# A change to a kernel

A Trainium2 kernel in Tile for eight cores. Each change is traced through the code before it is run; then its result is given, and at the end why.

## The reference

~~~python
import numpy as np
import jax
import jax.numpy as jnp
def _softmax(x, axis=-1):
    return jax.nn.softmax(x, axis=axis)
def _gelu(x):
    return jax.nn.gelu(x, approximate=True)
def _silu(x):
    return jax.nn.silu(x)
def _sigmoid(x):
    return jax.nn.sigmoid(x)
def _layernorm(x, axis=-1, eps=1e-05):
    m = jnp.mean(x, axis=axis, keepdims=True)
    v = jnp.var(x, axis=axis, keepdims=True)
    return (x - m) / jnp.sqrt(v + eps)
def _scatter_add(tgt, idx, src, axis=0):
    return tgt.at[idx].add(src)
def _segment_sum(src, seg, n):
    return jax.ops.segment_sum(src, seg, n)
kernel_name = 'mk_seq_postln_d1_jaxref_r8_bfee4a'
def setup_float32(seed: int=0):
    np.random.seed(seed)
    _w = jnp.asarray
    def _L0_attn_setup():
        import jax, jax.numpy as jnp
        import numpy as np
        B, L, D, H = (2, 256, 128, 16)
        C = D // H
        SCALE = 1.0 / np.sqrt(D).astype(np.float32)
        key = jax.random.key(0)
        ks = jax.random.split(key, 5)
        return {'x': jax.random.normal(ks[0], (B, L, D), dtype=jnp.float32), 'w_qkv': jax.random.normal(ks[1], (3 * D, D), dtype=jnp.float32) * (1.0 / np.sqrt(D)), 'b_qkv': jax.random.normal(ks[2], (3 * D,), dtype=jnp.float32) * 0.02, 'w_o': jax.random.normal(ks[3], (D, D), dtype=jnp.float32) * (1.0 / np.sqrt(D)), 'b_o': jax.random.normal(ks[4], (D,), dtype=jnp.float32) * 0.02}
    _L0_attn_in = _L0_attn_setup()
    def _L0_ffn_setup():
        import jax, jax.numpy as jnp
        import numpy as np
        NUM_EXPERTS = 8
        N_EMBD = 128
        D_FF = 4 * N_EMBD
        B, S = (4, 256)
        key = jax.random.key(0)
        ks = jax.random.split(key, 6)
        x = jax.random.normal(ks[0], (B, S, N_EMBD), dtype=jnp.float32)
        gate_w = jax.random.normal(ks[1], (N_EMBD, NUM_EXPERTS), dtype=jnp.float32) * 0.02
        w1 = jax.random.normal(ks[2], (NUM_EXPERTS, N_EMBD, D_FF), dtype=jnp.float32) * 0.02
        b1 = jnp.zeros((NUM_EXPERTS, D_FF), dtype=jnp.float32)
        w2 = jax.random.normal(ks[3], (NUM_EXPERTS, D_FF, N_EMBD), dtype=jnp.float32) * 0.02
        b2 = jnp.zeros((NUM_EXPERTS, N_EMBD), dtype=jnp.float32)
        return {'x': x, 'gate_w': gate_w, 'w1': w1, 'b1': b1, 'w2': w2, 'b2': b2}
    _L0_ffn_in = _L0_ffn_setup()
    _d = {'L0_attn_x': _L0_attn_in['x'], 'L0_attn_w_qkv': _L0_attn_in['w_qkv'], 'L0_attn_b_qkv': _L0_attn_in['b_qkv'], 'L0_attn_w_o': _L0_attn_in['w_o'], 'L0_attn_b_o': _L0_attn_in['b_o'], 'L0_ffn_gate_w': _L0_ffn_in['gate_w'], 'L0_ffn_w1': _L0_ffn_in['w1'], 'L0_ffn_b1': _L0_ffn_in['b1'], 'L0_ffn_w2': _L0_ffn_in['w2'], 'L0_ffn_b2': _L0_ffn_in['b2']}
    _x0 = _d['L0_attn_x']
    _d['L0_attn_x'] = jax.random.normal(jax.random.fold_in(jax.random.key(0), 1), (8, 512, 128), dtype=_x0.dtype)
    del _x0
    return _d
def reference_float32(L0_attn_x, L0_attn_w_qkv, L0_attn_b_qkv, L0_attn_w_o, L0_attn_b_o, L0_ffn_gate_w, L0_ffn_w1, L0_ffn_b1, L0_ffn_w2, L0_ffn_b2):
    def _L0_attn_ref(x, w_qkv, b_qkv, w_o, b_o):
        import jax, jax.numpy as jnp
        import numpy as np
        B, L, D, H = (2, 256, 128, 16)
        C = D // H
        SCALE = 1.0 / np.sqrt(D).astype(np.float32)
        b, l, d = x.shape
        h, c = (H, d // H)
        qkv = jnp.einsum('bld,ed->ble', x, w_qkv) + b_qkv
        q, k, v = jnp.split(qkv, 3, axis=-1)
        q = q.reshape(b, l, h, c)
        k = k.reshape(b, l, h, c)
        v = v.reshape(b, l, h, c)
        attn = jax.nn.softmax(jnp.einsum('blhc,bmhc->bhlm', q, k) * SCALE, axis=-1)
        heads = jnp.einsum('bhlm,bmhc->blhc', attn, v).reshape(b, l, d)
        return jnp.einsum('bld,ed->ble', heads, w_o) + b_o + x
    def _L0_ffn_ref(x, gate_w, w1, b1, w2, b2):
        import jax, jax.numpy as jnp
        import numpy as np
        NUM_EXPERTS = 8
        N_EMBD = 128
        D_FF = 4 * N_EMBD
        B, S = (4, 256)
        Bb, Ss, D = x.shape
        x_flat = x.reshape(-1, D)
        router_logits = x_flat @ gate_w
        router_probs = jax.nn.softmax(router_logits, axis=-1)
        expert_idx = jnp.argmax(router_probs, axis=-1)
        expert_w = jnp.take_along_axis(router_probs, expert_idx[:, None], axis=1)[:, 0]
        out = jnp.zeros_like(x_flat)
        for e in range(NUM_EXPERTS):
            h = jax.nn.gelu(x_flat @ w1[e] + b1[e], approximate=False)
            y = h @ w2[e] + b2[e]
            sel = expert_idx == e
            out = out + jnp.where(sel, expert_w, 0.0)[:, None] * y
        return out.reshape(Bb, Ss, D)
    x = L0_attn_x
    x = _layernorm(x + _L0_attn_ref(x, L0_attn_w_qkv, L0_attn_b_qkv, L0_attn_w_o, L0_attn_b_o), axis=-1)
    x = _layernorm(x + _L0_ffn_ref(x, L0_ffn_gate_w, L0_ffn_w1, L0_ffn_b1, L0_ffn_w2, L0_ffn_b2), axis=-1)
    return x
_drawn_inputs = setup_float32
def setup_float32(seed=0):
    import zlib
    import numpy as np
    out = dict(_drawn_inputs(seed))
    spreads = {'L0_ffn_b1': (0.0, 0.8), 'L0_ffn_b2': (0.0, 0.477)}
    factors = {'L0_attn_b_qkv': 4.89,
     'L0_attn_b_o': 5.421,
     'L0_ffn_gate_w': 3.068,
     'L0_ffn_w1': 6.179,
     'L0_ffn_w2': 5.617}
    for name, (base, spread) in spreads.items():
        noise = np.random.default_rng([zlib.crc32(name.encode()), seed]).standard_normal(out[name].shape)
        drawn = base * np.exp(spread * noise) if base else spread * noise
        out[name] = jnp.asarray(drawn.astype(out[name].dtype))
    for name, factor in factors.items():
        out[name] = (out[name] * factor).astype(out[name].dtype)
    return out
def setup_inputs():
    return {k: jnp.asarray(v).astype(jnp.bfloat16) for k, v in setup_float32(0).items()}
def reference(**inputs):
    out = reference_float32(**{k: v.astype(jnp.float32) for k, v in inputs.items()})
    return jax.tree.map(lambda v: v.astype(jnp.bfloat16), out)
~~~

## The kernel

This version passes the check below. Parts that the changes do not touch are left out, as marked.

~~~python
import numpy as np
import concourse.bass as bass
import concourse.tile as tile
from concourse import mybir
from concourse.libnrt import get_dma_mask_from_physical, PhysicalAddress, ArmIdentity
BF = mybir.dt.bfloat16
F16 = mybir.dt.float16
F32 = mybir.dt.float32
I32 = mybir.dt.int32
U32 = mybir.dt.uint32
AF = mybir.ActivationFunctionType
OP = mybir.AluOpType
AX = mybir.AxisListType
ET = mybir.EngineType
# ... lines 15 to 17 left out
NS = 3
# ... lines 19 to 21 left out
def phys_of(arm, logical):
    for k in range(128):
        a = ArmIdentity(arm.node_id_4 * 128 + k, n=512 if arm.node_id_4 else 128)
        if a.logical == logical:
            return k
    raise AssertionError
def kernel(tc, ins, outs):
# ... lines 29 to 31 left out
    wqkv, bqkv = ins["L0_attn_w_qkv"], ins["L0_attn_b_qkv"]
    wo, bo = ins["L0_attn_w_o"], ins["L0_attn_b_o"]
    gw, w1, b1, w2, b2 = (ins["L0_ffn_" + k] for k in ("gate_w", "w1", "b1", "w2", "b2"))
    ar = np.arange(128)
    cf = np.zeros((128, 3 * 128 + 4 + 8 + 8), np.float32)
    cf[:, 0:128] = np.eye(128)
    cf[:, 128:256] = ar[:, None] < ar[None, :]
    cf[:, 256:384] = (ar[:, None] // 8) == (ar[None, :] // 8)
    for i in range(4):
        cf[:, 384 + i] = ((ar // 8) % 4 == i)
    for e in range(8):
        cf[:, 388 + e] = ar + CAP * e
        cf[0, 396 + e] = CAP * e
    cf_d = nc.inline_tensor(cf, name="constf")
    from contextlib import ExitStack
    with ExitStack() as st:
        P1 = st.enter_context(tc.tile_pool(name="p1", bufs=1))
        PW = st.enter_context(tc.tile_pool(name="pw", bufs=3))
        PP = st.enter_context(tc.tile_pool(name="pp", bufs=8))
        psS = st.enter_context(tc.tile_pool(name="psS", bufs=2, space=bass.MemoryType.PSUM))
        psN = st.enter_context(tc.tile_pool(name="psN", bufs=1, space=bass.MemoryType.PSUM))
        psM = st.enter_context(tc.tile_pool(name="psM", bufs=3, space=bass.MemoryType.PSUM))
        nc.scalar.preload_act_table_set("natural_log_exp_and_others")
        def T(shape, dt, name):
            return P1.tile(shape, dt, name=name)
        x_sb = T([128, 4, 128], BF, "x_sb")
        nc.sync.dma_start(out=x_sb[:], in_=x[0].rearrange("(p t) d -> p t d", p=128))
        wq_sb = T([128, 3, 128], BF, "wq_sb")
        nc.scalar.dma_start(out=wq_sb[:], in_=wqkv[:, :].rearrange("(t p) d -> p t d", p=128))
        bq_sb = T([128, 3], BF, "bq_sb")
        nc.sync.dma_start(out=bq_sb[:], in_=bqkv[:].rearrange("(t p) -> p t", p=128))
        cst = T([128, 404], F32, "cst")
        nc.sync.dma_start(out=cst[:], in_=cf_d[:, :])
        wo_sb = T([128, 128], BF, "wo_sb")
        nc.sync.dma_start(out=wo_sb[:], in_=wo[:, :])
        gw_sb = T([128, 8], BF, "gw_sb")
        nc.sync.dma_start(out=gw_sb[:], in_=gw[:, :])
        w1_sb = T([128, 8, 512], BF, "w1_sb")
# ... lines 70 to 76 stand in the diff
        iof = T([128, 128], F32, "iof")
        idb = T([128, 128], BF, "idb")
        z32 = T([128, 512], BF, "z32")
# ... lines 80 to 86 stand in the diff
        ones16 = T([128, 128], F16, "ones16")
# ... lines 88 to 95 stand in the diff
            for n, s in enumerate(srcs):
                nc.tensor.transpose(ps[:, n * 128:(n + 1) * 128], s, idb[:])
            copy(dst, ps[:, 0:128 * len(srcs)])
        xT = T([128, 512], BF, "xT")
        wT = T([128, 384], BF, "wT")
        qT = T([128, 512], BF, "qT")
        kT = T([128, 512], BF, "kT")
        kTm = T([128, 4, 512], BF, "kTm")
        def proj(k):
            ps = psM.tile([128, 512], F32, name="ps_q", tag="m")
            nc.tensor.matmul(ps[:], lhsT=wT[:, k * 128:(k + 1) * 128], rhs=xT[:], start=True, stop=True)
            return ps
        with tc.manual_schedule(engines={ET.Activation, ET.PE, ET.DVE, ET.Pool}):
            nc.gpsimd.iota(iof[:], pattern=[[1, 128]], base=0, channel_multiplier=-1, allow_small_or_imprecise_dtypes=True)
            nc.vector.memset(z32[:], 0.0)
            nc.vector.tensor_scalar(idb[:], iof[:], 0.0, None, op0=OP.is_equal)
            warm = psS.tile([128, 2, 512], F32, name="S")
# ... lines 113 to 125 stand in the diff
            nc.vector.memset(ones16[:], 1.0)
            nc.vector.memset(onr[:], 0.0)
            nc.vector.memset(onr[0:1, :], 1.0)
            nc.vector.memset(onr[32:33, :], 1.0)
            transp(xT[:], [x_sb[:, t, :] for t in range(4)], nc.vector.tensor_copy)
            transp(wT[:, 128:256], [wq_sb[:, 1, :]], nc.scalar.copy)
            transp(wT[:, 0:128], [wq_sb[:, 0, :]], nc.scalar.copy)
            psk = proj(1)
            psq = proj(0)
            nc.vector.tensor_scalar(kTm[:, 0, :], psk[:], bqf[:, 1:2], cst[:, 384:385], op0=OP.add, op1=OP.mult)
# ... lines 136 to 146 stand in the diff
                sl = slice(mc * 128, (mc + 1) * 128)
                nc.tensor.matmul(psv[:, sl], lhsT=xT[:, sl], rhs=wT[:, 256:384], start=True, stop=True)
            for i in range(4):
                src = psv[:].rearrange("p (m j c) -> p m j c", m=4, j=4)[:, :, :, 8 * i:8 * i + 8]
                dst = vz[:, i].rearrange("p m (j c) -> p m j c", j=4)[:, :, :, 8 * i:8 * i + 8]
                nc.vector.tensor_copy(dst, src)
                if i < 3:
                    nc.vector.tensor_scalar(kTm[:, i + 1, :], kT[:], cst[:, 385 + i:386 + i], None, op0=OP.mult)
        WG = T([128, 136], BF, "WG")
        WGl = T([128, 8], BF, "WGl")
        XG = T([128, 136], BF, "XG")
        brow = T([128, 136], BF, "brow")
        csn = T([128, 8], F32, "csn")
        trib = T([128, 128], BF, "trib")
        blkb = T([128, 128], BF, "blkb")
# ... lines 162 to 178 stand in the diff
            nc.gpsimd.iota(iota8[:], pattern=[[1, 8]], base=0, channel_multiplier=0, allow_small_or_imprecise_dtypes=True)
            nc.gpsimd.iota(iosl[:], pattern=[[1, 8 * CAP]], base=0, channel_multiplier=0, allow_small_or_imprecise_dtypes=True)
# ... lines 181 to 189 stand in the diff
            nc.tensor.matmul(psg[:, 0:8], lhsT=wo_sb[:], rhs=gw_sb[:], start=True, stop=True)
            nc.tensor.matmul(psg[:, 8:16], lhsT=onesb[:], rhs=gw_sb[:], start=True, stop=True)
            nc.vector.tensor_copy(WG[:, 128:136], psg[:, 0:8])
            nc.vector.tensor_tensor(WGl[:], psg[:, 0:8], WG[:, 128:136], op=OP.subtract)
            nc.vector.tensor_scalar(csn[:], psg[:, 8:16], -1.0, None, op0=OP.mult)
        def derived_b():
            psb = psM.tile([1, 136], F32, name="ps_br", tag="m")
            kw = dict(skip_group_check=True)
            nc.tensor.matmul(psb[:, 0:128], lhsT=bo_sb[:], rhs=idb[:], start=True, stop=False, **kw)
            nc.tensor.matmul(psb[:, 128:136], lhsT=bo_sb[:], rhs=gw_sb[:], start=False, stop=False, **kw)
            nc.tensor.matmul(psb[:, 128:136], lhsT=bq_sb[:, 2:3], rhs=WGl[:], start=False, stop=False, **kw)
            nc.tensor.matmul(psb[:], lhsT=bq_sb[:, 2:3], rhs=WG[:], start=False, stop=True, **kw)
            nc.vector.tensor_copy(brow[0:1, :], psb[:])
            nc.vector.tensor_tensor(brow[32:33, :], psb[:], brow[0:1, :], op=OP.subtract)
        def guard(n):
            ps = psM.tile([128, 512], F32, name="ps_bd", tag="m")
            nc.tensor.matmul(ps[:], lhsT=blkb[:], rhs=sq[:, n, :], start=True, stop=True)
            nc.vector.tensor_reduce(mm[:, n:n + 1], ps[:], axis=AX.X, op=OP.max)
            if n == 1:
                nc.vector.tensor_tensor(bd[:], mm[:, 0:1], mm[:, 1:2], op=OP.mult)
        def guard_flag():
            db = T([128, 128], BF, "db")
            nc.vector.tensor_scalar(db[:], idb[:], bd[:], None, op0=OP.mult)
            ps2 = psM.tile([128, 128], F32, name="ps_bd2", tag="m")
            nc.tensor.matmul(ps2[:], lhsT=onesb[:], rhs=db[:], start=True, stop=True)
            bm = T([128, 1], F32, "bm")
            nc.vector.tensor_reduce(bm[:], ps2[:], axis=AX.X, op=OP.max)
# ... lines 217 to 224 stand in the diff
        headsT = T([128, 512], BF, "headsT")
        x1 = T([128, 5, 128], F32, "x1")
        x1b = T([128, 5, 128], BF, "x1b")
        pw_ = T([128, 5], F32, "pw_")
        oh = T([128, 5, 8], BF, "oh")
        yo = T([128, 4, 128], BF, "yo")
        perm = T([128, NS, 8 * CAP], BF, "perm")
        posT = T([128, NS * 128], F16, "posT")
        def qk(u):
            c, i, jp = u // 8, (u // 2) % 4, u % 2
            S = psS.tile([128, 2, 512], F32, name="S")
            for mc in range(4):
                for hh in range(2):
                    r = slice(32 * (2 * jp + hh), 32 * (2 * jp + hh) + 32)
                    nc.tensor.matmul(S[:, hh, mc * 128:(mc + 1) * 128], lhsT=kTm[r, i, mc * 128:(mc + 1) * 128],
                                     rhs=qT[r, c * 128:(c + 1) * 128], start=True, stop=True,
                                     tile_position=(32 * (2 * jp + hh), 0))
            pt = PP.tile([128, 2, 512], BF, name="pt")
            nc.scalar.activation(pt[:], S[:], AF.Exp, scale=SCALE)
# ... lines 244 to 261 stand in the diff
                    r = slice(32 * j, 32 * j + 32)
                    nc.tensor.matmul(nd[r, 0:256], lhsT=z32[:, 0:32], rhs=z32[:, 0:256], start=False, stop=True,
                                     tile_position=(0, 32 * j), **kw)
        def norm_rc(nd, fast):
            rc = PW.tile([128, 128], F32, name="rc")
            if fast:
                lg = PW.tile([128, 128], F32, name="lg")
                nc.scalar.activation(lg[:], nd[:, 128:256], AF.Ln)
                nc.scalar.activation(rc[:], lg[:], AF.Exp, scale=-1.0)
            else:
                nc.vector.reciprocal(rc[:], nd[:, 128:256])
            return rc
        def norm_mul(t, nd, rc):
            nc.vector.tensor_tensor(headsT[:, t * 128:(t + 1) * 128], nd[:, 0:128], rc[:], op=OP.mult)
        def z_mm(t, xt=None, ht=None):
            sl = slice(t * 128, (t + 1) * 128)
            xt = xT[:, sl] if xt is None else xt
            ht = headsT[:, sl] if ht is None else ht
            pz = psM.tile([128, 136], F32, name="ps_z", tag="m")
            kw = dict(skip_group_check=True)
            nc.tensor.matmul(pz[:], lhsT=xt, rhs=XG[:], start=True, stop=False, **kw)
            nc.tensor.matmul(pz[:], lhsT=onr[:], rhs=brow[:], start=False, stop=False, **kw)
# ... lines 284 to 297 stand in the diff
            L = PW.tile([128, 8], F32, name="L")
            nc.vector.scalar_tensor_tensor(L[:], csn[:], mv[:, 0:1], pz[:, 128:136], op0=OP.mult, op1=OP.add)
            mx = PW.tile([128, 8], F32, name="mx")
            nc.vector.max(mx[:], L[:])
            ix = PW.tile([128, 8], U32, name="ix")
            nc.vector.max_index(ix[:], mx[:], L[:])
            ixf = PW.tile([128, 1], F32, name="ixf")
            nc.vector.tensor_copy(ixf[:], ix[:, 0:1])
            nc.vector.tensor_scalar(oh[:, t, :], iota8[:], ixf[:], None, op0=OP.is_equal)
            return L, mx
        def x1_out(t, pz, mv, rs, which):
            dst = x1b if which == 0 else x1
            nc.vector.tensor_scalar(dst[:, t, :], pz[:, 0:128], mv[:, 0:1], rs[:], op0=OP.subtract, op1=OP.mult)
        def prob_pow(L, mx, rs):
            Ls = PW.tile([128, 8], F32, name="Ls")
            nc.vector.tensor_scalar(Ls[:], L[:], mx[:, 0:1], rs[:], op0=OP.subtract, op1=OP.mult)
            ex = PW.tile([128, 8], F32, name="ex")
            nc.gpsimd.tensor_tensor(ex[:], ebase[:], Ls[:], op=OP.pow)
            return ex
        def prob_sum(t, ex):
            sm = PW.tile([128, 1], F32, name="sm")
            nc.vector.reduce_sum(sm[:], ex[:], axis=AX.X)
            nc.vector.reciprocal(pw_[:, t:t + 1], sm[:])
        def post_dve(t, pz):
            mv, rs = ln_stats(pz[:, 0:128])
            L, mx = onehot(t, pz, mv)
            x1_out(t, pz, mv, rs, 0)
            x1_out(t, pz, mv, rs, 1)
            return prob_pow(L, mx, rs)
        def rank_mm(t):
            pk = psM.tile([128, 8], F32, name="ps_k", tag="m")
            nc.tensor.matmul(pk[:], lhsT=onr[:], rhs=baser[:], start=True, stop=False)
            for tt in range(t):
                nc.tensor.matmul(pk[:], lhsT=onesb[:], rhs=oh[:, tt, :], start=False, stop=False)
            nc.tensor.matmul(pk[:], lhsT=trib[:], rhs=oh[:, t, :], start=False, stop=True)
            return pk
        def rank_dve(t, pk):
            jk = PW.tile([128, 8], F32, name="jk")
            pos = PW.tile([128, 1], F32, name="pos")
            nc.vector.scalar_tensor_tensor(jk[:], pk[:], 1.0, oh[:, t, :], op0=OP.mult, op1=OP.mult, accum_out=pos[:])
            nc.vector.tensor_scalar(perm[:, t, :], iosl[:], pos[:], None, op0=OP.is_equal)
            dp = PW.tile([128, 128], F16, name="dp")
            nc.vector.tensor_scalar(dp[:], id16[:], pos[:], None, op0=OP.mult)
            return dp
        def pos_bc(t, dp):
            pp = psM.tile([128, 128], F32, name="ps_p", tag="m")
            nc.tensor.matmul(pp[:], lhsT=ones16[:], rhs=dp[:], start=True, stop=True)
            sl = slice(t * 128, (t + 1) * 128)
            nc.vector.tensor_copy(posT[:, sl], pp[:])
        def build_permT(es):
            for e in es:
                nc.vector.tensor_scalar(permT[0:CAP, e, :], posT[0:CAP, :], cst[0:CAP, 388 + e:389 + e], None, op0=OP.is_equal)
        xs = T([128, 8 * CAP], BF, "xs")
        permT = T([128, 8, NS * 128], BF, "permT")
        H = 4 * CAP
        def gather_mm(h):
            ps = psM.tile([128, H], F32, name="ps_g", tag="m")
            for t in range(NS):
                nc.tensor.matmul(ps[:], lhsT=x1b[:, t, :], rhs=perm[:, t, h * H:(h + 1) * H],
                                 start=(t == 0), stop=(t == NS - 1))
            return ps
        def gather_ev(h, ps):
            nc.vector.tensor_scalar(xs[:, h * H:(h + 1) * H], ps[:], 1.0, None, op0=OP.add)
        def overflow():
            ps = psM.tile([128, 8], F32, name="ps_c", tag="m")
            for t in range(NS):
                nc.tensor.matmul(ps[:], lhsT=onesb[:], rhs=oh[:, t, :], start=(t == 0), stop=(t == NS - 1))
# ... lines 365 to 373 stand in the diff
            for k in range(2):
                e = 2 * e2 + k
                for c in range(4):
                    nc.tensor.matmul(S[:, k, c * CAP:(c + 1) * CAP], lhsT=w1p[:, e, c * 128:(c + 1) * 128],
                                     rhs=xs[:, e * CAP:(e + 1) * CAP], start=True, stop=True)
            nc.scalar.activation(hs[:, 2 * e2:2 * e2 + 2].rearrange("p a b c -> p a (b c)"), S[:, :, 0:4 * CAP], AF.Gelu)
        ysb = T([128, 8, 128], BF, "ysb")
        def ffn2_sparse_mm(ps, h, ks):
            for k in ks:
                e = 4 * h + k
                for c in range(4):
                    nc.tensor.matmul(ps[0:CAP, k, :], lhsT=hs[:, e, c, :], rhs=w2_sb[:, e, c, :],
                                     start=(c == 0), stop=(c == 3))
        def ffn2_sparse_ev(ps, h):
            nc.vector.tensor_tensor(ysb[0:CAP, 4 * h:4 * h + 4, :], ps[0:CAP], b2bc[0:CAP, 4 * h:4 * h + 4, :], op=OP.add)
        def combine_mm(t):
            ps = psN.tile([128, 128], F32, name="ps_cb", tag="nd")
            for e in range(8):
                nc.tensor.matmul(ps[:], lhsT=permT[0:CAP, e, t * 128:(t + 1) * 128], rhs=ysb[0:CAP, e, :],
                                 start=(e == 0), stop=(e == 7))
            return ps
        def combine_acc(t, ps):
            a = PW.tile([128, 128], F32, name="acc_s")
            nc.vector.scalar_tensor_tensor(a[:], ps[:], pw_[:, t:t + 1], x1[:, t, :], op0=OP.mult, op1=OP.add)
            return a
        def final_out(dst, a, mv, rs):
            nc.vector.tensor_scalar(dst, a[:], mv[:, 0:1], rs[:], op0=OP.subtract, op1=OP.mult)
        x1T = T([128, 128], BF, "x1T")
        def x1_transpose(t):
            ps = psM.tile([128, 128], BF, name="ps_xt", tag="m")
            nc.tensor.transpose(ps[:], x1b[:, t, :], idb[:])
            nc.vector.tensor_scalar(x1T[:], ps[:], 1.0, None, op0=OP.add)
        def ffn1_dense(e2):
            S = psS.tile([128, 2, 512], F32, name="S")
            for k in range(2):
                e = e2 * 2 + k
                for c in range(4):
                    nc.tensor.matmul(S[:, k, c * 128:(c + 1) * 128], lhsT=w1p[:, e, c * 128:(c + 1) * 128],
                                     rhs=x1T[:], start=True, stop=True)
# ... lines 413 to 418 stand in the diff
            psg = psM.tile([8, 128], F32, name="ps_gt", tag="m")
            nc.tensor.transpose(psg[:], G[:], cst[:, 0:128])
            GT = PW.tile([8, 128], BF, name="GT")
# ... lines 422 to 428 stand in the diff
            psy = psM.tile([128, 2, 128], F32, name="ps_y", tag="m")
            for k in range(2):
                for c in range(4):
                    nc.tensor.matmul(psy[:, k, :], lhsT=h[:, k, c * 128:(c + 1) * 128], rhs=w2_sb[:, 2 * e2 + k, c, :],
                                     start=(c == 0), stop=(c == 3))
            return psy
        def ffn2_dense_acc(e2, psy, G, acc):
            for k in range(2):
                e = 2 * e2 + k
                nc.vector.scalar_tensor_tensor(acc[:], psy[:, k, :], G[:, e:e + 1], acc[:], op0=OP.mult, op1=OP.add)
        def ffn2_dense(e2, h, G, acc):
            ffn2_dense_acc(e2, ffn2_dense_mm(e2, h), G, acc)
        def exact_tile(t):
            qf = T([128, 128], BF, "qf")
            nc.vector.tensor_copy(qf[:], qT[:, bass.ds(t * 128, 128)])
            xf = T([128, 128], BF, "xf")
            nc.vector.tensor_copy(xf[:], xT[:, bass.ds(t * 128, 128)])
            ph = psM.tile([128, 128], F32, name="ps_h", tag="m")
            for j in range(4):
                for i in range(4):
                    r = slice(32 * j, 32 * j + 32)
                    d0 = 32 * j + 8 * i
                    S = psS.tile([128, 2, 512], F32, name="S")
                    nc.tensor.matmul(S[:, 0, :], lhsT=qf[r, :], rhs=kTm[r, i, :], start=True, stop=True,
                                     tile_position=(32 * j, 0))
                    m = PW.tile([128, 1], F32, name="em")
                    nc.vector.reduce_max(m[:], S[:, 0, :], axis=AX.X)
                    nm = PW.tile([128, 1], F32, name="enm")
                    nc.vector.tensor_scalar(nm[:], m[:], -SCALE, None, op0=OP.mult)
                    pe = PP.tile([128, 2, 512], BF, name="pt")
                    dn = PW.tile([128, 1], F32, name="edn")
                    nc.scalar.activation(pe[:, 0, :], S[:, 0, :], AF.Exp, bias=nm[:], scale=SCALE, accum_out=dn[:])
                    rd = PW.tile([128, 1], F32, name="erd")
                    nc.vector.reciprocal(rd[:], dn[:])
                    nc.vector.tensor_scalar(pe[:, 0, :], pe[:, 0, :], rd[:], None, op0=OP.mult)
                    pst = psM.tile([128, 512], BF, name="ps_et", tag="m")
                    for mc in range(4):
                        nc.tensor.transpose(pst[:, mc * 128:(mc + 1) * 128], pe[:, 0, mc * 128:(mc + 1) * 128], idb[:])
                    nc.vector.tensor_copy(pe[:, 1, :], pst[:])
                    for mc in range(4):
                        nc.tensor.matmul(ph[:, d0:d0 + 8], lhsT=pe[:, 1, mc * 128:(mc + 1) * 128],
                                         rhs=vz[:, i, mc, d0:d0 + 8], start=(mc == 0), stop=(mc == 3))
            hb = PW.tile([128, 128], BF, name="hb")
            nc.vector.tensor_copy(hb[:], ph[:])
            hf = T([128, 128], BF, "hf")
            transp(hf[:], [hb[:]], nc.vector.tensor_copy)
            prob_sum(4, post_dve(4, z_mm(4, xf[:], hf[:])))
            x1_transpose(4)
            G, acc = dense_init(4)
# ... lines 478 to 509 stand in the diff
                for u in (2 * P + 2, 2 * P + 3):
                    if u < 32:
                        pts[u] = qk(u)
            def attn_av(P):
                c, i = P // 4, P % 4
                if i == 0:
                    nds[c] = psN.tile([128, 512], F32, name="nd", tag="nd")
                av(nds[c], i, (pts.pop(2 * P), pts.pop(2 * P + 1)))
            folds = {2: (0,), 3: (1,), 4: (2,), 6: (3,), 7: (4,), 8: (5,), 10: (6,), 11: (7,)}
            for P in range(15):
                attn_qk(P)
                c, i = P // 4 - 1, P % 4
                if i != 0:
                    if i == 1:
                        attn_av(P - 1)
                    attn_av(P)
                if i == 3:
                    norm_mul(P // 4, nds[P // 4], norm_rc(nds[P // 4], False))
                if P == 0:
# ... lines 529 to 542 stand in the diff
                    pos_bc(c, dp[c])
                    prob_sum(c, ex[c])
                if P == 14:
                    overflow()
# ... lines 547 to 568 stand in the diff
            ys0 = psM.tile([128, 4, 128], F32, name="ps_ys", tag="m")
            ffn2_sparse_mm(ys0, 0, (0, 1))
            hd = [ffn1_dense(0)]
            prob_sum(3, ex3)
# ... lines 573 to 589 stand in the diff
            ffn2_dense(2, hd[2], G3, acc3)
            a2 = combine_acc(2, combine_mm(2))
# ... lines 592 to 607 stand in the diff
~~~

## The check

Each version is built for the chip and then run in the instruction-level simulator with its race detector on. The run must end, and the outputs must be finite and agree with the reference within bounds. A version can fail by a data race, a semaphore race, a deadlock, NaN or inf, wrong values, a read of memory that it has not written, or a refusal by the build. The simulator fills memory that was never written with NaN and refuses most reads of bytes that still belong to an earlier tile. Tile gives a tile its slot at its first write; tiles of one tag take their slots in the order in which the code first writes them, while other ready work may be reordered; a deadlock over slots is found when the kernel is built.

## Change 1, to the kernel above

~~~diff
--- before.py
+++ after.py
@@ -70,7 +70,8 @@
         nc.sync.dma_start(out=w1_sb[:], in_=w1[:, :, :].rearrange("e p f -> p e f"))
         bo_sb = T([128, 1], BF, "bo_sb")
         nc.sync.dma_start(out=bo_sb[:], in_=bo[:].rearrange("(e o) -> e o", o=1))
-        b1r = T([128, 8, 512], BF, "b1r")
+        b1z = T([128, 8, 512], BF, "b1z")
+        wd = T([128, 8, 512], BF, "wd")
         w2_sb = T([128, 8, 4, 128], BF, "w2_sb")
         b2_sb = T([8, 128], BF, "b2_sb")
         b2bc = T([128, 8, 128], BF, "b2bc")
@@ -80,7 +81,6 @@
         onz = T([128, 4, 32], BF, "onz")
         vz = T([128, 4, 4, 128], BF, "vz")
         nones = T([128, 128], BF, "nones")
-        onr128 = T([128, 128], BF, "onr128")
         mhalf = T([128, 1], F32, "mhalf")
         ebase = T([128, 8], F32, "ebase")
         onesb = T([128, 128], BF, "onesb")
@@ -88,8 +88,7 @@
         onr = T([128, 128], BF, "onr")
         iota8 = T([128, 8], F32, "iota8")
         iosl = T([128, 8 * CAP], F16, "iosl")
-        landA = T([128, 8, NS, 128], BF, "landA")
-        landB = T([128, 8, 128], BF, "landB")
+        land = T([128, 8, 4, 128], BF, "land")
         bqf = T([128, 3], F32, "bqf")
         def transp(dst, srcs, copy):
             ps = psM.tile([128, 512], BF, name="ps_t", tag="m")
@@ -113,13 +112,12 @@
             for k in range(8):
                 nc.tensor.matmul(warm[:, k % 2, :], lhsT=z32[:, 0:128], rhs=z32[:], start=True, stop=True)
             nc.gpsimd.memset(vz[:].rearrange("p a b c -> p (a b c)").bitcast(U32), 0)
+            nc.gpsimd.memset(b1z[:].rearrange("p a b -> p (a b)").bitcast(U32), 0)
             nc.gpsimd.tensor_copy(bqf[:], bq_sb[:])
             nc.vector.memset(onz[:], 0.0)
             for i in range(4):
                 nc.vector.memset(onz[:, i, 8 * i:8 * i + 8], 1.0)
             nc.vector.memset(nones[:], -1.0 / 128)
-            nc.vector.memset(onr128[:], 0.0)
-            nc.vector.memset(onr128[0:1, :], 1.0 / 128)
             nc.vector.memset(mhalf[:], -0.5)
             nc.vector.memset(ebase[:], float(np.e))
             nc.vector.memset(onesb[:], 1.0)
@@ -136,11 +134,10 @@
             nc.scalar.activation(qT[:], psq[:], AF.Identity, bias=bqf[:, 0:1])
             nc.scalar.activation(kT[:], psk[:], AF.Identity, bias=bqf[:, 1:2])
             transp(wT[:, 256:384], [wq_sb[:, 2, :]], nc.vector.tensor_copy)
-            nc.gpsimd.memset(b1r[:].rearrange("p a b -> p (a b)").bitcast(U32), 0)
+        nc.sync.dma_start(out=b1z[0:1], in_=b1[:, :].rearrange("(o e) f -> o e f", o=1))
         nc.sync.dma_start(out=w2_sb[:], in_=w2[:, :, :].rearrange("e (c p) d -> p e c d", p=128))
         nc.sync.dma_start(out=b2_sb[:], in_=b2[:, :])
         nc.sync.dma_start(out=b2bc[:], in_=b2[:, :].rearrange("(o e) d -> o e d", o=1).broadcast_to([128, 8, 128]))
-        nc.sync.dma_start(out=b1r[0:1], in_=b1[:, :].rearrange("(o e) f -> o e f", o=1))
         def v_proj():
             psv = psM.tile([128, 512], F32, name="ps_v", tag="m")
             for mc in range(4):
@@ -162,17 +159,15 @@
         id16 = T([128, 128], F16, "id16")
         baser = T([128, 8], BF, "baser")
         flag = T([128, 1], I32, "flag")
-        fmask = T([128, 64], U32, "fmask")
-        yoX = T([128, 4, 128], BF, "yoX")
         fb = T([128, 1], F32, "fb")
         w1p = T([128, 8, 512], BF, "w1p")
         sq = T([128, 2, 512], BF, "sq")
         mm = T([128, 2], F32, "mm")
         bd = T([128, 1], F32, "bd")
-        def pool_consts():
-            nc.gpsimd.tensor_copy(blkb[:], cst[:, 256:384])
-            nc.gpsimd.tensor_tensor(sq[:, 0, :], qT[:], qT[:], op=OP.mult)
-            nc.gpsimd.tensor_tensor(sq[:, 1, :], kT[:], kT[:], op=OP.mult)
+        def pool_wd(es):
+            for e in es:
+                nc.gpsimd.tensor_tensor(wd[:, e, :], w1_sb[:, e, :], b1z[:, e, :], op=OP.subtract)
+        def pool_a():
             nc.gpsimd.memset(brow[:], 0.0)
             nc.gpsimd.tensor_scalar(XG[:, 0:128], cst[:, 0:128], 2.0, None, op0=OP.mult)
             nc.gpsimd.tensor_scalar(XG[:, 128:136], gw_sb[:], 2.0, None, op0=OP.mult)
@@ -181,9 +176,14 @@
             nc.gpsimd.tensor_copy(trib[:], cst[:, 128:256])
             nc.gpsimd.tensor_copy(baser[:], cst[:, 396:404])
             nc.gpsimd.tensor_copy(id16[:], cst[:, 0:128])
-            nc.gpsimd.memset(landA[:].rearrange("p a b c -> p (a b c)").bitcast(U32), 0)
-            nc.gpsimd.memset(yoX[:].rearrange("p a b -> p (a b)").bitcast(U32), 0)
-            nc.gpsimd.memset(landB[:].rearrange("p a b -> p (a b)").bitcast(U32), 0)
+            nc.gpsimd.tensor_copy(blkb[:], cst[:, 256:384])
+            pool_wd(range(5))
+        def pool_b():
+            pool_wd(range(5, 8))
+            nc.gpsimd.tensor_tensor(sq[:, 0, :], qT[:], qT[:], op=OP.mult)
+            nc.gpsimd.tensor_tensor(sq[:, 1, :], kT[:], kT[:], op=OP.mult)
+        def pool_c():
+            nc.gpsimd.memset(land[:].rearrange("p a b c -> p (a b c)").bitcast(U32), 0)
         def derived_a():
             transp(WG[:, 0:128], [wo_sb[:]], nc.vector.tensor_copy)
             psg = psM.tile([128, 16], F32, name="ps_wg", tag="m")
@@ -217,8 +217,7 @@
             nc.vector.tensor_scalar(fb[:], bm[:], (SAFE / SCALE) ** 2, None, op0=OP.is_gt)
         def fold_mm(e):
             ps = psM.tile([128, 512], F32, name="ps_w1", tag="m")
-            nc.tensor.matmul(ps[:], lhsT=nones[:], rhs=w1_sb[:, e, :], start=True, stop=False)
-            nc.tensor.matmul(ps[:], lhsT=onr128[:], rhs=b1r[:, e, :], start=False, stop=True)
+            nc.tensor.matmul(ps[:], lhsT=nones[:], rhs=wd[:, e, :], start=True, stop=True)
             return ps
         def fold_add(e, ps):
             nc.vector.tensor_tensor(w1p[:, e, :], ps[:], w1_sb[:, e, :], op=OP.add)
@@ -244,18 +243,14 @@
             return pt
         def av(nd, i, pts):
             kw = dict(skip_group_check=True)
-            if i == 0:
-                for j in range(4):
-                    r = slice(32 * j, 32 * j + 32)
-                    nc.tensor.matmul(nd[r, 0:256], lhsT=z32[:, 0:32], rhs=z32[:, 0:256], start=True, stop=False,
-                                     tile_position=(0, 32 * j), **kw)
             for mc in range(4):
                 for dn in range(2):
                     for j in range(4):
                         r = slice(32 * j, 32 * j + 32)
                         nc.tensor.matmul(nd[r, dn * 128:(dn + 1) * 128],
                                          lhsT=onz[:, i, :] if dn else vz[:, i, mc, r],
-                                         rhs=pts[j // 2][:, j % 2, mc * 128:(mc + 1) * 128], start=False, stop=False,
+                                         rhs=pts[j // 2][:, j % 2, mc * 128:(mc + 1) * 128],
+                                         start=(i == 0 and mc == 0 and dn == 0), stop=False,
                                          tile_position=(0, 32 * j), **kw)
             if i == 3:
                 for j in range(4):
@@ -284,14 +279,14 @@
             nc.tensor.matmul(pz[:, 128:136], lhsT=ht, rhs=WGl[:], start=False, stop=False, **kw)
             nc.tensor.matmul(pz[:], lhsT=ht, rhs=WG[:], start=False, stop=True, **kw)
             return pz
-        def ln_stats(src):
+        def ln_stats(src, mv=None, rs=None):
             bs = PW.tile([128, 6], F32, name="bs")
             nc.vector.bn_stats(bs[:], src)
-            mv = PW.tile([128, 2], F32, name="mv")
+            mv = PW.tile([128, 2], F32, name="mv") if mv is None else mv
             nc.vector.bn_aggr(mv[:], bs[:])
             ve = PW.tile([128, 1], F32, name="ve")
             nc.vector.tensor_scalar(ve[:], mv[:, 1:2], EPS, None, op0=OP.add)
-            rs = PW.tile([128, 1], F32, name="rs")
+            rs = PW.tile([128, 1], F32, name="rs") if rs is None else rs
             nc.gpsimd.tensor_tensor(rs[:], ve[:], mhalf[:], op=OP.pow)
             return mv, rs
         def onehot(t, pz, mv):
@@ -365,9 +360,6 @@
             cm = T([128, 1], F32, "cm")
             nc.vector.tensor_reduce(cm[:], ps[:], axis=AX.X, op=OP.max)
             nc.vector.tensor_scalar(flag[:], cm[:], float(CAP), fb[:], op0=OP.is_gt, op1=OP.max)
-            nc.vector.tensor_copy(fmask[:], flag[:].broadcast_to([128, 64]))
-        def pick(t):
-            nc.vector.copy_predicated(yo[:, t, :].bitcast(U32), fmask[:], yoX[:, t, :].bitcast(U32))
         hs = T([128, 8, 4, CAP], BF, "hs")
         def ffn1_sparse(e2):
             S = psS.tile([128, 2, 512], F32, name="S")
@@ -413,6 +405,9 @@
             h = PP.tile([128, 2, 512], BF, name="pt")
             nc.scalar.activation(h[:], S[:], AF.Gelu)
             return h
+        acc3 = T([128, 128], F32, "acc3")
+        mv3 = T([128, 2], F32, "mv3")
+        rs3 = T([128, 1], F32, "rs3")
         def dense_init(t):
             G = PW.tile([128, 8], F32, name="G")
             nc.vector.tensor_scalar(G[:], oh[:, t, :], pw_[:, t:t + 1], None, op0=OP.mult)
@@ -422,7 +417,7 @@
             nc.vector.tensor_copy(GT[:], psg[:])
             psb = psM.tile([128, 128], F32, name="ps_b", tag="m")
             nc.tensor.matmul(psb[:], lhsT=GT[:], rhs=b2_sb[:], start=True, stop=True)
-            acc = PW.tile([128, 128], F32, name="acc")
+            acc = acc3
             nc.vector.tensor_tensor(acc[:], psb[:], x1[:, t, :], op=OP.add)
             return G, acc
         def ffn2_dense_mm(e2, h):
@@ -478,32 +473,15 @@
             for e2 in range(4):
                 ffn2_dense(e2, ffn1_dense(e2), G, acc)
             yt = T([128, 128], BF, "yt")
-            final_out(yt[:], acc, *ln_stats(acc[:]))
-            nc.vector.tensor_copy(yoX[:, bass.ds(t, 1), :].rearrange("p o d -> p (o d)"), yt[:])
+            ln_stats(acc[:], mv3, rs3)
+            final_out(yt[:], acc, mv3, rs3)
+            nc.vector.tensor_copy(yo[:, bass.ds(t, 1), :].rearrange("p o d -> p (o d)"), yt[:])
         def exact_all():
             with tc.For_i(0, 4, 1) as t:
                 exact_tile(t)
-        cc_cm = tc.collective(replica_groups=[list(range(8))], shared_outs=[landA[:], landB[:]], sems=2)
-        def send(cc, land, src, sem, first):
-            for arm in tc.SwitchCoreId([ET.Pool], n=128):
-                rank = arm.logical % 8
-                base = arm.logical - rank
-                root = phys_of(arm, base)
-                if rank != 0:
-                    pa = PhysicalAddress.from_phys(root)
-                    cc.remote_dma(land[:, rank], src, remote_sem=sem, pid=pa.pnc, routing_id=pa.rid,
-                                  dma_engine_mask=get_dma_mask_from_physical(int(arm) % 128, root))
-                else:
-                    if first:
-                        cc.wait_entry_barrier(synchronizes=[landA[:], landB[:]])
-                    inc = 0
-                    for r in range(1, 8):
-                        inc += bin(get_dma_mask_from_physical(phys_of(arm, base + r), int(arm) % 128)).count("1")
-                    cc.wait_inc(sem, inc, acquire=[land[:]])
         with tc.manual_schedule(engines={ET.Activation, ET.PE, ET.DVE, ET.Pool}):
             pts = {0: qk(0), 1: qk(1)}
-            pool_consts()
-            cc = cc_cm.__enter__()
+            pool_a()
             v_proj()
             nds, ex, dp = {}, {}, {}
             def attn_qk(P):
@@ -529,14 +507,18 @@
                     derived_a()
                 if P == 2:
                     derived_b()
-                if P in (5, 9):
-                    guard(P // 4 - 1)
-                if P == 12:
+                if P in (9, 10):
+                    guard(P - 9)
+                if P == 13:
                     guard_flag()
                 for e in folds.get(P, ()):
                     fold_add(e, fold_mm(e))
                 if c >= 0 and i == 0:
                     ex[c] = post_dve(c, z_mm(c))
+                    if c == 0:
+                        pool_b()
+                    if c == 1:
+                        pool_c()
                 if c >= 0 and i == 1:
                     dp[c] = rank_dve(c, rank_mm(c))
                 if c >= 0 and i == 2:
@@ -547,22 +529,19 @@
                     gather_ev(0, gather_mm(0))
             attn_av(15)
             rc3 = norm_rc(nds[3], True)
-            rv = nc.values_load(flag[0:1, 0:1], min_val=0, max_val=1, skip_runtime_bounds_check_because="0 or 1 by is_gt")
-            with tc.If(rv > 0, preferred_fallthrough_block=False):
-                exact_all()
+            g1 = gather_mm(1)
             norm_mul(3, nds[3], rc3)
             pz = z_mm(3)
             build_permT(range(0, 2))
             ffn1_sparse(0)
             ffn1_sparse(1)
             mv, rs = ln_stats(pz[:, 0:128])
+            gather_ev(1, g1)
+            x1_out(3, pz, mv, rs, 0)
             L, mx = onehot(3, pz, mv)
-            g1 = gather_mm(1)
-            x1_out(3, pz, mv, rs, 0)
             x1_transpose(3)
-            gather_ev(1, g1)
+            ex3 = prob_pow(L, mx, rs)
             x1_out(3, pz, mv, rs, 1)
-            ex3 = prob_pow(L, mx, rs)
             ffn1_sparse(2)
             ffn1_sparse(3)
             build_permT(range(2, 8))
@@ -573,17 +552,16 @@
             hd.append(ffn1_dense(1))
             ffn2_sparse_mm(ys0, 0, (2, 3))
             ffn2_sparse_ev(ys0, 0)
-            G3, acc3 = dense_init(3)
             hd.append(ffn1_dense(2))
+            G3, _ = dense_init(3)
+            ffn2_dense(0, hd[0], G3, acc3)
+            hd.append(ffn1_dense(3))
             ys1 = psM.tile([128, 4, 128], F32, name="ps_ys", tag="m")
-            ffn2_sparse_mm(ys1, 1, (0, 1))
-            hd.append(ffn1_dense(3))
-            ffn2_sparse_mm(ys1, 1, (2, 3))
+            ffn2_sparse_mm(ys1, 1, (0, 1, 2, 3))
             ffn2_sparse_ev(ys1, 1)
-            ffn2_dense(0, hd[0], G3, acc3)
+            ffn2_dense(1, hd[1], G3, acc3)
             a0 = combine_acc(0, combine_mm(0))
             f0 = ln_stats(a0[:])
-            ffn2_dense(1, hd[1], G3, acc3)
             a1 = combine_acc(1, combine_mm(1))
             f1 = ln_stats(a1[:])
             final_out(yo[:, 0, :], a0, *f0)
@@ -592,16 +570,31 @@
             f2 = ln_stats(a2[:])
             final_out(yo[:, 1, :], a1, *f1)
             ffn2_dense(3, hd[3], G3, acc3)
-            f3 = ln_stats(acc3[:])
+            ln_stats(acc3[:], mv3, rs3)
             final_out(yo[:, 2, :], a2, *f2)
-            for t in range(NS):
-                pick(t)
-            send(cc, landA, yo[:, 0:NS, :], cc.sems[0], True)
-            final_out(yo[:, 3, :], acc3, *f3)
-            pick(3)
-            send(cc, landB, yo[:, 3, :], cc.sems[1], False)
-            cc_cm.__exit__(None, None, None)
+            rv = nc.values_load(flag[0:1, 0:1], min_val=0, max_val=1, skip_runtime_bounds_check_because="0 or 1 by is_gt")
+            with tc.If(rv > 0, preferred_fallthrough_block=False):
+                exact_all()
+            final_out(yo[:, 3, :], acc3, mv3, rs3)
+        with tc.collective(replica_groups=[list(range(8))], shared_outs=[land[:]], sems=2) as cc:
+            parts = (slice(0, NS), slice(NS, 4))
+            for arm in tc.SwitchCoreId([ET.Pool], n=128):
+                rank = arm.logical % 8
+                base = arm.logical - rank
+                root = phys_of(arm, base)
+                if rank != 0:
+                    pa = PhysicalAddress.from_phys(root)
+                    for sem, sl in zip(cc.sems, parts):
+                        cc.remote_dma(land[:, rank, sl], yo[:, sl], remote_sem=sem, pid=pa.pnc, routing_id=pa.rid,
+                                      dma_engine_mask=get_dma_mask_from_physical(int(arm) % 128, root))
+                else:
+                    cc.wait_entry_barrier(synchronizes=[land[:]])
+                    for sem, sl in zip(cc.sems, parts):
+                        inc = 0
+                        for r in range(1, 8):
+                            inc += bin(get_dma_mask_from_physical(phys_of(arm, base + r), int(arm) % 128)).count("1")
+                        cc.wait_inc(sem, inc, acquire=[land[:, :, sl]])
         ov = out[:, :, :].rearrange("r (p t) d -> p r t d", p=128)
         nc.sync.dma_start(out=ov[:, 0], in_=yo[:])
-        nc.sync.dma_start(out=ov[:, 1:8, 0:NS], in_=landA[:, 1:8])
-        nc.scalar.dma_start(out=ov[:, 1:8, NS], in_=landB[:, 1:8])
+        nc.sync.dma_start(out=ov[:, 1:8, 0:NS], in_=land[:, 1:8, 0:NS])
+        nc.scalar.dma_start(out=ov[:, 1:8, NS:4], in_=land[:, 1:8, NS:4])
~~~

### Trace

1. Hunks in order.
   - b1r becomes b1z, wd is added and onr128 goes; landA and landB become land [128,8,4,128].
   - The b1z memset moves early on Pool, and its row DMA moves ahead of w2.
   - fmask and yoX go; pool_consts splits into pool_a, pool_b and pool_c.
   - fold_mm is one matmul over wd.
   - av loses its zeroing matmuls and gets a conditional start.
   - ln_stats takes optional mv and rs; pick goes; acc3, mv3 and rs3 are persistent.
   - exact_tile writes yo directly; send goes; guards move to P = 9, 10 and 13.
   - The tail is reordered, with the If moved behind the dense tile. The collective opens after the scheduled block, with one SwitchCoreId.

2. Does the new fold give the same weights? `wd[:, e, :] = w1_sb - b1z`, and nones is -1/128 everywhere. The product is -mean(w1) + (1/128)·sum over p of b1z. b1z is b1 in row 0 and zero in rows 1..127, so the term is b1/128, which is what `onr128[0:1]` gave. xs carries x1b + 1, so 128·b1/128 = b1 returns. wd is bf16: row 0 holds w1 - b1, of order 0.8, with error near 2^-9 relative, spread over one addend of the sum. That is about 0.002 on a pre-activation and does not threaten the values.

3. Who writes b1z before it is read? `nc.gpsimd.memset(b1z...bitcast(U32), 0)` covers 4096 bf16 elements, an even count. Then `dma_start(out=b1z[0:1], ...)` overwrites row 0, and pool_wd reads. The code order is memset, DMA, read, and Tile derives both dependencies. Pool waits on a DMA that waits on an earlier Pool instruction, so no cycle forms. Subtracting two SBUF operands on GpSimd touches no PSUM.

4. Is each wd slice produced ahead of its fold? pool_a precedes the loop and makes slices 0..4. pool_b is called where c == 0 and i == 0, so P = 4, and makes 5, 6 and 7. Folds use 0 at P = 2, 1 at P = 3, 2 at P = 4, 3 at 6, 4 at 7, 5 at 8, 6 at 10 and 7 at 11. Slice 5 is written in code at P = 4 and read at P = 8. Every read follows its write.

5. Could in-order Pool block something that Pool itself waits for? At P = 4, Pool runs the two pow instructions of post_dve(0), then pool_b, whose inputs are w1_sb, b1z, qT and kT, all made earlier. PE at P = 2 waits for wd slice 0, which needs DMAs and the earlier Pool memset of b1z. No back edge exists.

6. Guard: sq is written at P = 4 and blkb in pool_a. guard(0) runs at P = 9 and guard(1) at 10; the latter forms bd from both mm columns. guard_flag at 13 writes fb, and overflow at 14 reads it for flag. All four are in sequence.

7. Does av still start from clean sums? For i = 0, mc = 0, dn = 0, each j issues a start into `nd[r, 0:128]`. The Trainium skill's PSUM page says a first_mm clears the written bits over the whole 2 KiB bank for the quadrants that the output touches. r is 32 partitions, exactly one quadrant. Next comes dn = 1 without start into columns 128:256; the bits there are clear, so it overwrites, and NaN or an old tile's bytes cannot be added. At mc = 1, dn = 0, start is False and the bits are set, so it adds. A middle trip, i = 2, never starts. At i = 3 the closing z32 matmul adds zero on 0:256. Between dn = 0 for j and dn = 1 for j, PE order holds, and the skill states that matmuls complete in program order. A start for j = 1 touches a different quadrant from j = 0 and erases nothing. derived_b relies on the same clearing for its columns 128:136.

8. psM has three slots; can the early g1 jam it? In first-write order near the tail: g1, pz, ps_xt, ys0, ps_gt, ps_b, psy(0), ys1, psy(1).
   - ys0 needs g1 released: gather_ev(1) on DVE follows norm_mul, build_permT(0..1) and ln_stats(pz), and pz itself needs only norm_mul and free slots.
   - ps_gt takes the slot that the ps_xt copy frees, earlier on DVE.
   - ps_b takes the slot of pz, released by `x1_out(3, pz, mv, rs, 1)`, which is earlier. psy(0) needs ffn2_sparse_ev(ys0, 0), which stands before dense_init.
   - ys1 needs the GT copy; psy(1) follows the ps_b addition.

   Each release precedes its waiter on DVE and needs no later PE work.

9. The psN slot: combine_mm(0) needs nds[3] released by norm_mul(3). combine_mm(1) needs combine_acc(0), which DVE reaches after ffn2_dense(1). PE has issued those matmuls already. psS frees on each Gelu. PP holds four hd tiles out of eight slots.

10. PW with three slots: acc_s holds a0, a1 and a2, and mv and rs hold f0, f1 and f2. Tile 3's pair now lives in mv3 and rs3. Tile 3's earlier mv and rs are last read by x1_out(3,..,1), ahead of f0. G3 is the only G before the If. None runs short.

11. Does the late If corrupt the fast result? Before it, yo 0..2 are written and acc3, mv3 and rs3 hold tile 3. If flag is 0, `final_out(yo[:, 3, :], acc3, mv3, rs3)` finishes tile 3. If flag is 1, exact_tile overwrites acc3, mv3, rs3, x1T and index 4 of x1, x1b, oh and pw_. The fast path's last use of x1T is ffn1_dense(3), before the If. Trips t = 0..3 write yo[:, t]; after t = 3 the persistent tiles hold exact tile 3, so the trailing final_out rewrites the same value. Earlier yo rows stay as exact wrote them. Both branches agree, and no PSUM tile is live across the branch.

12. Collective. land is zeroed in full in pool_c, so the reads by nonzero ranks' output DMAs are of written bytes. The context opens after that memset in code, and the root still calls `wait_entry_barrier(synchronizes=[land[:]])`. Shapes: `land[:, rank, 0:3]` against `yo[:, 0:3]` is [128,3,128], and 3:4 gives [128,1,128]. sems[0] gets one DMA from each of ranks 1..7, and inc sums those seven masks; sems[1] likewise. Neither semaphore is shared between the two transfers. The acquires cover `land[:, :, 0:3]` and `[3:4]`, together all that the output DMAs read. The senders' wait for the root's readiness is inside the collective, which is not printed; the Trainium skill does not say how it is done.

13. Names: onr128, b1r, yoX, fmask and cc_cm have no printed use left. Lines between the hunks that are left out cannot be checked. Space: wd adds 8 KiB and removals return about 3 KiB; the large tiles sum far below 208 KiB.

14. Weighing: no step left a fault open. The riskiest new access is the unstarted dn = 1 matmul into columns 128:256 of nd, closed by `start=(i == 0 and mc == 0 and dn == 0)`, whose clearing spans the bank in that quadrant. Next comes the collective's late entry, whose internals are unseen. The forecast is that the version passes.

Verdict before the run: it passes the check (chance of passing: 82 in 100).

### Result

The version passed the check.

## Why change 1 passed

A near version gave wrong values:

~~~text
AssertionError: relative error 1.122425e+00 > 2e-2
assert 1.1224254788874364 < 0.02
~~~

From that version to this one:

~~~diff
--- before.py
+++ after.py
@@ -71,5 +71,5 @@
         bo_sb = T([128, 1], BF, "bo_sb")
         nc.sync.dma_start(out=bo_sb[:], in_=bo[:].rearrange("(e o) -> e o", o=1))
-        b1bc = T([128, 8, 512], BF, "b1bc")
+        b1z = T([128, 8, 512], BF, "b1z")
         wd = T([128, 8, 512], BF, "wd")
         w2_sb = T([128, 8, 4, 128], BF, "w2_sb")
@@ -113,4 +113,5 @@
                 nc.tensor.matmul(warm[:, k % 2, :], lhsT=z32[:, 0:128], rhs=z32[:], start=True, stop=True)
             nc.gpsimd.memset(vz[:].rearrange("p a b c -> p (a b c)").bitcast(U32), 0)
+            nc.gpsimd.memset(b1z[:].rearrange("p a b -> p (a b)").bitcast(U32), 0)
             nc.gpsimd.tensor_copy(bqf[:], bq_sb[:])
             nc.vector.memset(onz[:], 0.0)
@@ -134,5 +135,5 @@
             nc.scalar.activation(kT[:], psk[:], AF.Identity, bias=bqf[:, 1:2])
             transp(wT[:, 256:384], [wq_sb[:, 2, :]], nc.vector.tensor_copy)
-        nc.sync.dma_start(out=b1bc[:], in_=b1[:, :].rearrange("(o e) f -> o e f", o=1).broadcast_to([128, 8, 512]))
+        nc.sync.dma_start(out=b1z[0:1], in_=b1[:, :].rearrange("(o e) f -> o e f", o=1))
         nc.sync.dma_start(out=w2_sb[:], in_=w2[:, :, :].rearrange("e (c p) d -> p e c d", p=128))
         nc.sync.dma_start(out=b2_sb[:], in_=b2[:, :])
@@ -166,5 +167,5 @@
         def pool_wd(es):
             for e in es:
-                nc.gpsimd.tensor_tensor(wd[:, e, :], w1_sb[:, e, :], b1bc[:, e, :], op=OP.subtract)
+                nc.gpsimd.tensor_tensor(wd[:, e, :], w1_sb[:, e, :], b1z[:, e, :], op=OP.subtract)
         def pool_a():
             nc.gpsimd.memset(brow[:], 0.0)
~~~

The place that the near version broke is the bias folded into the weights. `fold_mm` multiplies `wd` by `nones`, which is -1/128 everywhere, so every row of `w1p` becomes w1 - mean(w1) plus 1/128 of the subtracted operand's sum over 128 partitions. `gather_ev` adds 1.0 to x1b. A normalised x1b sums to about zero over the 128 features, so the features of xs sum to about 128: the mean(w1) terms cancel, and a row constant of b1/128 returns one b1, up to rounding.

That constant needs a subtracted operand that sums to one b1 over the partitions; here that is b1 on one partition and zero on the other 127. The Pool memset of `b1z` and then `dma_start(out=b1z[0:1], ...)` give this.

The near version filled `b1bc` on all 128 partitions by `.broadcast_to([128, 8, 512])`. The sum is then 128·b1, each row gains b1, and the pre-activation gains 128·b1. With b1 drawn at spread 0.8, Gelu receives offsets near a hundred. The message gives relative error 1.122425e+00 against 2e-2 and names no line, but only the b1 operand differs between the versions, so the tie is firm. The deciding rule is arithmetic in the code. Step 2 of the trace reaches it.

The trace in hindsight. The forecast was right. Step 2 decided it: "b1z is b1 in row 0 and zero in rows 1..127" and "128·b1/128 = b1 returns", which recounts correctly; with all 128 rows filled the same sum returns 128·b1. Step 3 adds the write order, memset and then the DMA into row 0, that leaves b1 in row 0 and zero in rows 1..127. The byte counts of step 13 recount: wd is 8192 bytes, and onr128, fmask, yoX and the three PW slots of acc return 3072. Step 14 ranked the unstarted dn = 1 matmul as riskiest, not the fold. Step 12 left open how senders learn that the root is ready; the pass shows that the simulator found no fault there, but not how it is done, and no chip run is shown.

To carry over. When a bias is folded into weights through an all-ones or averaging matmul, count how many partitions carry the bias and multiply by both contractions before accepting a broadcast in place of a single row.
